# Expert weight split in ascending order, with experts 0 and E-1 left resident and the router columns permuted to match

A Trainium2 kernel in raw Bass, reviewed for correctness before it was run.

## The reference

~~~python
import numpy as np
import jax
import jax.numpy as jnp
def _softmax(x, axis=-1):
    return jax.nn.softmax(x, axis=axis)
def _gelu(x):
    return jax.nn.gelu(x, approximate=True)
def _silu(x):
    return jax.nn.silu(x)
def _sigmoid(x):
    return jax.nn.sigmoid(x)
def _layernorm(x, axis=-1, eps=1e-05):
    m = jnp.mean(x, axis=axis, keepdims=True)
    v = jnp.var(x, axis=axis, keepdims=True)
    return (x - m) / jnp.sqrt(v + eps)
def _scatter_add(tgt, idx, src, axis=0):
    return tgt.at[idx].add(src)
def _segment_sum(src, seg, n):
    return jax.ops.segment_sum(src, seg, n)
kernel_name = 'mk_xattn_ffn_d1_seqx_r4_1d5aa1'
def setup_inputs(seed: int=0):
    np.random.seed(seed)
    _w = jnp.asarray
    def _rec_inputs():
        import jax
        import jax.numpy as jnp
        _rk = jax.random.key(seed)
        x = -0.0003929 + 0.9999 * jax.random.normal(jax.random.fold_in(_rk, 1), (8, 512, 256), jnp.float32)
        _lenS = 512 - jax.random.randint(jax.random.fold_in(_rk, 7), (8,), 0, max(1, 512 // 4) + 1, jnp.int32)
        _lenS2 = 64 - jax.random.randint(jax.random.fold_in(_rk, 8), (8,), 0, max(1, 64 // 4) + 1, jnp.int32)
        _ctx_768P = jax.random.normal(jax.random.fold_in(_rk, 11), (8, 16, 192), jnp.float32)
        _ctx_768c = jax.random.dirichlet(jax.random.fold_in(_rk, 511), 0.3 * jnp.ones((16,), jnp.float32), (8, 64))
        _ctx_768t = jnp.einsum('bsk,bkd->bsd', _ctx_768c, _ctx_768P)
        _ctx_768t = _ctx_768t * jax.lax.rsqrt(jnp.mean(jnp.square(_ctx_768t)) + 1e-12) * 0.953939
        ctx_768 = -0.00055796 + 0.999787 * (_ctx_768t + 0.3 * jax.random.normal(jax.random.fold_in(_rk, 611), (8, 64, 192), jnp.float32))
        return (x, ctx_768)
    x, ctx_768 = _rec_inputs()
    def _L0_xattn_setup():
        import jax, jax.numpy as jnp
        import numpy as np
        IMAGE_DIM = 256
        TEXT_DIM = 192
        NUM_HEADS = 16
        HEAD_DIM = IMAGE_DIM // NUM_HEADS
        key = jax.random.key(seed)
        ks = jax.random.split(key, 14)
        B, N, M = (4, 1024, 128)
        s_img = 1.0 / np.sqrt(IMAGE_DIM)
        s_txt = 1.0 / np.sqrt(TEXT_DIM)
        s_ff = 1.0 / np.sqrt(2 * IMAGE_DIM)
        return {'x': jax.random.normal(ks[0], (B, N, IMAGE_DIM), jnp.float32), 'y': jax.random.normal(ks[1], (B, M, TEXT_DIM), jnp.float32), 'Wq': jax.random.normal(ks[2], (IMAGE_DIM, IMAGE_DIM), jnp.float32) * s_img, 'bq': jax.random.normal(ks[3], (IMAGE_DIM,), jnp.float32) * s_img, 'Wk': jax.random.normal(ks[4], (TEXT_DIM, IMAGE_DIM), jnp.float32) * s_txt, 'bk': jax.random.normal(ks[5], (IMAGE_DIM,), jnp.float32) * s_txt, 'Wv': jax.random.normal(ks[6], (TEXT_DIM, IMAGE_DIM), jnp.float32) * s_txt, 'bv': jax.random.normal(ks[7], (IMAGE_DIM,), jnp.float32) * s_txt, 'W1': jax.random.normal(ks[8], (IMAGE_DIM, 2 * IMAGE_DIM), jnp.float32) * s_img, 'b1': jax.random.normal(ks[9], (2 * IMAGE_DIM,), jnp.float32) * s_img, 'W2': jax.random.normal(ks[10], (2 * IMAGE_DIM, IMAGE_DIM), jnp.float32) * s_ff, 'b2': jax.random.normal(ks[11], (IMAGE_DIM,), jnp.float32) * s_ff}
    _L0_xattn_all = _L0_xattn_setup()
    _L0_xattn_in = {k: v for k, v in _L0_xattn_all.items() if k in ('Wq', 'bq', 'Wk', 'bk', 'Wv', 'bv', 'W1', 'b1', 'W2', 'b2')}
    del _L0_xattn_all
    def _L0_ffn_setup():
        import jax, jax.numpy as jnp
        import numpy as np
        B, S, DIM, FFN, E = (4, 512, 256, 1024, 8)
        key = jax.random.key(seed)
        k0, k1, k2, k3 = jax.random.split(key, 4)
        scale = 0.02
        return {'hidden_states': jax.random.normal(k0, (B, S, DIM), jnp.float32), 'router_w': jax.random.normal(k1, (DIM, E), jnp.float32) * scale, 'router_b': jnp.zeros((E,), jnp.float32), 'w1': jax.random.normal(k2, (E, DIM, 2 * FFN), jnp.float32) * scale, 'w2': jax.random.normal(k3, (E, FFN, DIM), jnp.float32) * scale}
    _L0_ffn_all = _L0_ffn_setup()
    _L0_ffn_in = {k: v for k, v in _L0_ffn_all.items() if k in ('router_w', 'router_b', 'w1', 'w2')}
    del _L0_ffn_all
    return {'x': x, 'ctx_768': ctx_768, 'L0_xattn_Wq': _L0_xattn_in['Wq'], 'L0_xattn_bq': _L0_xattn_in['bq'], 'L0_xattn_Wk': _L0_xattn_in['Wk'], 'L0_xattn_bk': _L0_xattn_in['bk'], 'L0_xattn_Wv': _L0_xattn_in['Wv'], 'L0_xattn_bv': _L0_xattn_in['bv'], 'L0_xattn_W1': _L0_xattn_in['W1'], 'L0_xattn_b1': _L0_xattn_in['b1'], 'L0_xattn_W2': _L0_xattn_in['W2'], 'L0_xattn_b2': _L0_xattn_in['b2'], 'L0_ffn_router_w': _L0_ffn_in['router_w'], 'L0_ffn_router_b': _L0_ffn_in['router_b'], 'L0_ffn_w1': _L0_ffn_in['w1'], 'L0_ffn_w2': _L0_ffn_in['w2']}
def reference(x, ctx_768, L0_xattn_Wq, L0_xattn_bq, L0_xattn_Wk, L0_xattn_bk, L0_xattn_Wv, L0_xattn_bv, L0_xattn_W1, L0_xattn_b1, L0_xattn_W2, L0_xattn_b2, L0_ffn_router_w, L0_ffn_router_b, L0_ffn_w1, L0_ffn_w2):
    import jax
    import jax.numpy as jnp
    def _L0_xattn_ref(x, y, Wq, bq, Wk, bk, Wv, bv, W1, b1, W2, b2):
        import jax, jax.numpy as jnp
        import numpy as np
        IMAGE_DIM = 256
        TEXT_DIM = 192
        NUM_HEADS = 16
        HEAD_DIM = IMAGE_DIM // NUM_HEADS
        B, N, _ = x.shape
        M = y.shape[1]
        q = (x @ Wq + bq).reshape(B, N, NUM_HEADS, HEAD_DIM)
        k = (y @ Wk + bk).reshape(B, M, NUM_HEADS, HEAD_DIM)
        v = (y @ Wv + bv).reshape(B, M, NUM_HEADS, HEAD_DIM)
        scale = 1.0 / np.sqrt(HEAD_DIM)
        scores = jnp.einsum('bnhd,bmhd->bhnm', q, k) * scale
        attn = jax.nn.softmax(scores, axis=-1)
        out = jnp.einsum('bhnm,bmhd->bnhd', attn, v).reshape(B, N, IMAGE_DIM)
        h = jax.nn.relu(out @ W1 + b1)
        return h @ W2 + b2
    def _L0_ffn_ref(hidden_states, router_w, router_b, w1, w2):
        import jax, jax.numpy as jnp
        import numpy as np
        B, S, DIM, FFN, E = (4, 512, 256, 1024, 8)
        b, s, d = hidden_states.shape
        x = hidden_states.reshape(-1, d)
        logits = x @ router_w + router_b
        route = jax.nn.softmax(logits, axis=1)
        max_prob = jnp.max(route, axis=1, keepdims=True)
        max_ind = jnp.argmax(route, axis=1)
        out = jnp.zeros_like(x)
        num_experts = w1.shape[0]
        for e in range(num_experts):
            h = x @ w1[e]
            a, g = jnp.split(h, 2, axis=1)
            y = jax.nn.silu(a) * g @ w2[e]
            out = jnp.where((max_ind == e)[:, None], y, out)
        out = out * max_prob
        return out.reshape(b, s, d)
    x = x + _L0_xattn_ref(_layernorm(x, axis=-1), ctx_768, L0_xattn_Wq, L0_xattn_bq, L0_xattn_Wk, L0_xattn_bk, L0_xattn_Wv, L0_xattn_bv, L0_xattn_W1, L0_xattn_b1, L0_xattn_W2, L0_xattn_b2)
    x = x + _L0_ffn_ref(_layernorm(x, axis=-1), L0_ffn_router_w, L0_ffn_router_b, L0_ffn_w1, L0_ffn_w2)
    return x
_drawn_inputs = setup_inputs
def setup_inputs(seed=0):
    import zlib
    import numpy as np
    out = dict(_drawn_inputs(seed))
    spreads = {'L0_ffn_router_b': (0.0, 0.8)}
    factors = {'L0_xattn_bq': 6.241,
     'L0_xattn_bk': 8.0,
     'L0_ffn_router_w': 8.0,
     'L0_ffn_w1': 8.0,
     'L0_ffn_w2': 8.0}
    for name, (base, spread) in spreads.items():
        noise = np.random.default_rng([zlib.crc32(name.encode()), seed]).standard_normal(out[name].shape)
        drawn = base * np.exp(spread * noise) if base else spread * noise
        out[name] = jnp.asarray(drawn.astype(out[name].dtype))
    for name, factor in factors.items():
        out[name] = (out[name] * factor).astype(out[name].dtype)
    return out
~~~

## The kernel before

This version passed the check below.

Parts that the change does not touch are left out, as marked.

~~~python
from contextlib import ExitStack
import concourse.bass as bass
from concourse import mybir
F32 = mybir.dt.float32
F32R = mybir.dt.float32r
I32 = mybir.dt.int32
U32 = mybir.dt.uint32
ALU = mybir.AluOpType
ACT = mybir.ActivationFunctionType
AX = mybir.AxisListType.X
P = 128
EPS = 1e-5
RSQRT_MAGIC = float(0x5F3759DF)
SOFTMAX_SCALE = 0.25
def xattn_moe_kernel(nc, x, ctx_in, Wq, bq, Wk, bk, Wv, bv, W1, b1, W2, b2, router_w, router_b, w1, w2, out):
    B, S, D = x.shape
    _, M, DT = ctx_in.shape
    HD = 16
    NH = D // HD
    KC = D // P
    HC = NH // KC
    PAIRS = NH // 2
    VW = 2 * HD + 2
    FH = W1.shape[1]
    MC = FH // P
    E = router_w.shape[1]
    F = w2.shape[1]
    FC = F // P
    T = B * S
    NT = T // P
    TPB = S // P
    NST = NT + E - 1
    NSLOT = 3
    RESIDENT = 2
    NB = 3
    GROUPS = NST // NB
    assert NST % NB == 0 and NT % TPB == 0
    SK = HC * M
    DT1 = DT - P
    WQ = 2 * F // 4
    UNIT = KC * WQ + 2 * D
    EXPERT = 4 * 2 * UNIT
    x_rows = x.rearrange("b s d -> (b s) d")
    out_rows = out.rearrange("b s d -> (b s) d")
    ctx_rows = ctx_in.rearrange("b m d -> (b m) d")
    CT = B * M // P
    x2_d = nc.dram_tensor("x2_rows", [T, D], F32).ap()
    xn_d = nc.dram_tensor("x2_normed_rows", [T, D], F32).ap()
    we_d = nc.dram_tensor("split_experts", [E, P, EXPERT], F32).ap()
    with ExitStack() as st:
        def sb(name, shape, dt=F32):
            return st.enter_context(nc.sbuf_tensor(name, shape, dt))
        def sem(name):
            return st.enter_context(nc.semaphore(name))
# ... lines 55 to 58 left out
        score_banks = st.enter_context(nc.psum_tensor("score_banks", [P, 1024], F32))
        bank = [score_banks[:, 0:512], score_banks[:, 512:1024]]
        bank += [st.enter_context(nc.psum_tensor(f"bank{i}", [P, 512], F32)) for i in range(2, 8)]
        SETUP = CT * DT + 2 * B * 2 * M + KC * B * M + 4 * D + MC * D
        VBD = B * PAIRS * VW
        with ExitStack() as early:
            early.enter_context(nc.sbuf_tensor("first_slots", [P, (NSLOT - 1) * EXPERT], F32R))
            setup = early.enter_context(nc.sbuf_tensor("setup", [P, SETUP], F32))
            vbd = early.enter_context(nc.sbuf_tensor("vbd", [P, VBD], F32))
            parts_a = early.enter_context(nc.sbuf_tensor("parts_a", [P, EXPERT - SETUP - VBD], F32R))
        we = sb("we", [P, NSLOT * EXPERT], F32R)
        parts_b = sb("parts_b", [P, NT * P], F32R)
        ident = sb("ident", [P, P])
# ... lines 72 to 75 left out
        token_no = sb("token_no", [P, NT])
        rank_desc = sb("rank_desc", [P, E])
        tile_thr = sb("tile_thr", [P, NT])
        upto = sb("upto", [P, E * E])
# ... lines 80 to 111 left out
        PAD = (NT // 2) * E
# ... lines 113 to 136 left out
        TC = NST + NST % 2
# ... lines 138 to 146 left out
        cum_i = sb("cum_i", [P, E], I32)
        we_raw = [sb("we_raw", [P, UNIT])] + [setup[:, i * UNIT:(i + 1) * UNIT] for i in range(TPB - 1)]
        g_xn = x_ln[0:NB]
        g_x2 = x_res[0:NB]
# ... lines 151 to 157 left out
        o_sb = views(w1a_sb, NB * [D])
        names = """ident_done consts wk_in wv_in ctx_in wq_in w1_in w2_in rw_in bias_in xb2_done
            ctxT_ps ctxT_done k_ps kT_done kbd_done v_ps vbd_done vbd_zero
            ln_step xn_done xyT_ps xyT_done q_ps qh_done q_done sc_ps max_done sub_done exp_done pt_ps pt_done
            pv_ps inv_done attn_done ot_ps ot_done h_ps h_done hh_done hl_done y_ps x2_done yn_done lg_ps
            rt_dve rt_exp rank_ps top_parts slot_part tok_part table_ps tables_done
            w_ready w2a_split unit_h unit_done gT_ps gTh_done gT_done up_ps silu_done hid_done hidT_ps hidTh_done hidT_done down_ps final_done ix_done held""".split()
        s = {n: sem(n) for n in names}
        x_in = [sem(f"x_in{i}") for i in range(TPB)]
        x2_out = [sem(f"x2_out{i}") for i in range(2)]
        yn_out = [sem(f"yn_out{i}") for i in range(2)]
        we_in = [sem(f"we_in{i}") for i in range(NSLOT)]
        raw_in = [sem(f"raw_in{i}") for i in range(TPB)]
        xr_in = [sem(f"xr_in{i}") for i in range(TPB)]
        unit_out = [sem(f"unit_out{i}") for i in range(TPB)]
        gxn_in = [sem(f"gxn_in{i}") for i in range(NB)]
        gx2_in = [sem(f"gx2_in{i}") for i in range(NB)]
        o_out = [sem(f"o_out{i}") for i in range(NB)]
        block = st.enter_context(nc.Block())
        def valid(t):
            return not isinstance(t, int) or 0 <= t < NT
        def steps(eng, step, before={}):
            for c in range(-2, TPB):
                if c in before:
                    before[c]()
                step(0, c)
            with eng.Fori(1, NT // TPB - 1) as k:
                for c in range(TPB):
                    step(k, c)
            for c in range(TPB + 4):
                step(NT // TPB - 1, c)
        def unit_at(k, c):
            slot = 0 if isinstance(k, int) and k == E - 1 else 1
            return slot * EXPERT + c * 2 * UNIT
        def keys_of(compute, b):
            for src, dst in ((kT_h, kbd_h), (kT_l, kbd_l)):
                for a in range(KC):
                    last = compute.tensor_tensor(dst[:, a * SK:(a + 1) * SK].rearrange("p (h m) -> p h m", h=HC),
                                                 src[:, bass.ds(b * M + a * B * M, M)].unsqueeze(1).to_broadcast([P, HC, M]),
                                           head_mask[:].rearrange("p (h m) -> p h m", h=HC), ALU.mult)
            last.then_inc(s["kbd_done"], 1)
        def hold(eng):
            eng.sem_inc(s["held"], 1)
        @block.sync
        def _(sp):
            def load_x(k, c):
                t = TPB * k + c
                sp.dma_start(x_ln[c % TPB][:], x_rows[bass.ds(t * P, P), :]).then_inc(x_in[c % TPB], 16)
            def load_res(k, c):
                t = TPB * k + c
                sp.dma_start(x_res[c % TPB][:], x_rows[bass.ds(t * P, P), :]).then_inc(xr_in[c % TPB], 16)
            for c in range(TPB):
                load_x(0, c)
            load_res(0, 0)
            sp.dma_start(b2_sb[:], b2.rearrange("(a n) -> a n", a=1).to_broadcast([P, D])).then_inc(s["bias_in"], 16)
            def load_raw(k, c):
                raw, done = we_raw[c], raw_in[c]
                e = E - 1 - k
                src1 = w1.rearrange("e (a p) n -> p (e a) n", p=P)
                sp.dma_start(raw[:, 0:KC * WQ].rearrange("p (a n) -> p a n", a=KC),
                             src1[:, bass.ds(e * KC, KC), c * WQ:(c + 1) * WQ]).then_inc(done, 16)
                src2 = w2.rearrange("e (m p) n -> p (e m) n", p=P)
                sp.dma_start(raw[:, KC * WQ:UNIT].rearrange("p (m n) -> p m n", m=2),
                             src2[:, bass.ds(e * FC + 2 * c, 2), :]).then_inc(done, 16)
            load_raw(0, 0)
            load_res(0, 1)
            sp.wait_ge(s["v_ps"], B)
            sp.wait_ge(s["kT_done"], KC + 2)
            for c in range(1, TPB):
                load_raw(0, c)
            def loads(e):
                return len([f for f in range(RESIDENT, e + 1) if f % NSLOT == e % NSLOT])
            def announce(e):
                sp.wait_ge(we_in[e % NSLOT], 16 * TPB * loads(e))
                sp.sem_inc(s["w_ready"], 1)
            def step(k, c):
                t = TPB * k + c
                if valid(t + TPB) and not (isinstance(t, int) and t < 0):
                    sp.wait_ge(s["xn_done"], t + 1)
                    hold(sp)
                    load_x(k + 1, c)
                if valid(t - 1) and valid(t + 1):
                    if valid(t - 3):
                        sp.wait_ge(x2_out[(c + 1) % 2], 16 * (2 * k + (c - 3) // 2 + 1))
                        hold(sp)
                        sp.wait_ge(s["yn_done"], t - 2)
                        hold(sp)
                    load_res(k, c + 1)
                if valid(t - 2):
                    sp.wait_ge(s["unit_done"], t - 1)
                    hold(sp)
                    if valid(t + 2):
                        load_raw(k + (c + 2) // TPB, (c + 2) % TPB)
                    ku, cu = k + (c - 2) // TPB, (c - 2) % TPB
                    if not isinstance(ku, int) or ku < E - 1:
                        cols = slice(EXPERT + cu * 2 * UNIT, EXPERT + (cu + 1) * 2 * UNIT)
                        dst = we_d.rearrange("e p n -> (e p) n")[bass.ds((E - 1 - ku) * P, P), cu * 2 * UNIT:(cu + 1) * 2 * UNIT]
                        sp.dma_start(dst, we[:, cols].bitcast(F32)).then_inc(unit_out[cu], 16)
                if valid(t - 2):
                    u = t - 2
                    sp.wait_ge(s["x2_done"], u + 1)
                    hold(sp)
                    sp.dma_start(x2_d[bass.ds(u * P, P), :], x_res[(c - 2) % TPB][:]).then_inc(x2_out[c % 2], 16)
                    sp.wait_ge(s["yn_done"], u + 1)
                    hold(sp)
                    sp.dma_start(xn_d[bass.ds(u * P, P), :], yn[c % 2][:]).then_inc(yn_out[c % 2], 16)
            steps(sp, step)
            sp.wait_ge(s["tables_done"], 1)
            sp.sem_inc(s["w_ready"], RESIDENT)
            for c in range(TPB):
                sp.wait_ge(unit_out[c], 16 * (E - 1))
            for b in range(NB):
                sp.wait_ge(gx2_in[b], 16)
            for e in range(RESIDENT, E):
                if e > RESIDENT:
                    announce(e - 1)
                if e >= NSLOT:
                    used = sp.value_load(cum_i[0:1, e - NSLOT:e - NSLOT + 1], min_val=0, max_val=NST)
                    sp.wait_ge(s["down_ps"], used + 1)
                    hold(sp)
                sl = e % NSLOT
                for q in range(TPB):
                    if q > 0:
                        sp.wait_ge(we_in[sl], 16 * (TPB * (loads(e) - 1) + q))
                    cols = slice(q * 2 * UNIT, (q + 1) * 2 * UNIT)
                    sp.dma_start(we[:, sl * EXPERT + cols.start:sl * EXPERT + cols.stop].bitcast(F32), we_d[e, :, cols]).then_inc(we_in[sl], 16)
            announce(E - 1)
        @block.tensor
        def _(pe):
            mm = nc.tensor.matmul
            pe.wait_ge(s["ident_done"], 1)
            pe.wait_ge(s["ctx_in"], 16)
            for j in range(CT):
                nc.tensor.transpose(bank[0][:, j * P:(j + 1) * P], ctx_sb[:, j * DT:j * DT + P], ident[:])
                last = nc.tensor.transpose(bank[1][0:DT1, j * P:(j + 1) * P], ctx_sb[:, j * DT + P:(j + 1) * DT], ident[:])
            last.then_inc(s["ctxT_ps"], 1)
            pe.wait_ge(s["ctxT_done"], 2)
            pe.wait_ge(s["wk_in"], 32)
            c0 = ctxT0[:].rearrange("p (b two m) -> p b two m", b=B, two=2)
            c1 = ctxT1[:].rearrange("p (b two m) -> p b two m", b=B, two=2)
            for c in range(KC):
                mm(bank[2 + c][:], wk0_sb[:, c * P:(c + 1) * P], c0[:, :, 0, :], start=True, stop=False)
                mm(bank[2 + c][:], wk1_sb[:, c * P:(c + 1) * P], c1[:, :, 0, :], start=False, stop=True).then_inc(s["k_ps"], 1)
            def values():
                pe.wait_ge(s["wv_in"], 32)
                for b in range(B):
                    if b >= 2:
                        pe.wait_ge(s["vbd_done"], b - 1)
                    dst = bank[6 + b % 2][:, 0:D]
                    mm(dst, ctxT0[:, b * 2 * M:(b + 1) * 2 * M], wv0_sb[:], start=True, stop=False)
                    mm(dst, ctxT1[:, b * 2 * M:(b + 1) * 2 * M], wv1_sb[:], start=False, stop=True).then_inc(s["v_ps"], 1)
            def step(k, c):
                t = TPB * k + c
                if valid(t):
                    pe.wait_ge(s["q_done"], KC * (t + 1))
                    pe.wait_ge(s["kbd_done"], k + c // TPB + 1)
                    if not isinstance(t, int) or t > 0:
                        pe.wait_ge(s["sub_done"], t)
                    for a in range(KC):
                        q_h, q_l = qT_h[:, a * P:(a + 1) * P], qT_l[:, a * P:(a + 1) * P]
                        k_h, k_l = kbd_h[:, a * SK:(a + 1) * SK], kbd_l[:, a * SK:(a + 1) * SK]
                        mm(bank[a][:], q_l, k_h, start=True, stop=False)
                        mm(bank[a][:], q_h, k_l, start=False, stop=False)
                        mm(bank[a][:], q_h, k_h, start=False, stop=True).then_inc(s["sc_ps"], 1)
                u = t - 1
                if isinstance(u, int) and u == 0:
                    pe.wait_ge(s["vbd_done"], B)
                if valid(u):
# ... lines 326 to 359 left out
                u = t + 1
                if isinstance(u, int) and u == 0:
                    pe.wait_ge(s["wq_in"], 16)
                if valid(u):
# ... lines 364 to 370 left out
                if valid(u):
                    pe.wait_ge(s["attn_done"], u + 1)
                    if valid(t + 1) or valid(t - 3):
                        pe.wait_ge(s["xyT_done"], t + 2)
                    for a in range(KC):
# ... lines 376 to 386 left out
                u = t - 1
                if isinstance(u, int) and u == 0:
                    pe.wait_ge(s["w1_in"], 16)
                if valid(u):
                    pe.wait_ge(s["ot_done"], u + 1)
                    if not isinstance(u, int) or u > 0:
                        pe.wait_ge(s["h_done"], MC * u)
                    for m in range(MC):
                        for a in range(KC):
                            last = mm(bank[7][:, m * P:(m + 1) * P], w1a_sb[:, a * FH + m * P:a * FH + (m + 1) * P],
                                      attnT[:, a * P:(a + 1) * P], start=(a == 0), stop=(a == KC - 1))
                    last.then_inc(s["h_ps"], 1)
                u = t - 3
                if isinstance(u, int) and u == 0:
                    pe.wait_ge(s["rw_in"], 16)
                if valid(u):
                    pe.wait_ge(s["xyT_done"], t + 2)
                    if valid(t + 1):
                        pe.wait_ge(s["q_done"], KC * (t + 2))
                    for a in range(KC):
                        last = mm(bank[5][:, bass.ds(u * E + 256, E)], ynT[:, a * P:(a + 1) * P], rw_sb[:, a * E:(a + 1) * E],
                                  start=(a == 0), stop=(a == KC - 1))
                    last.then_inc(s["lg_ps"], 1)
            steps(pe, step, before={0: values})
            pe.wait_ge(s["rt_dve"], ONEHOT)
            mm(bank[6][:, 0:NT * E], before[:], onehot[:], start=True, stop=True)
            mm(bank[7][:, 0:NT * E], ones[:], onehot[:], start=True, stop=True).then_inc(s["rank_ps"], 1)
            pe.wait_ge(s["tok_part"], 3)
            for j in range(NT):
# ... lines 416 to 420 left out
            pe.wait_ge(s["tables_done"], 1)
            pe.sem_inc(s["down_ps"], 1)
            def transposes(i, b, count):
                pe.wait_ge(gxn_in[b], count)
# ... lines 425 to 427 left out
            def up(i, half, off):
                if half == 0:
                    pe.wait_ge(s["gT_done"], i + 1)
                if not isinstance(i, int) or i > 0:
                    pe.wait_ge(s["hid_done"], 2 * i - 1 + half)
                for a in range(KC):
                    x_h, x_l = gT_h[:, a * P:(a + 1) * P], gT_l[:, a * P:(a + 1) * P]
                    for g in range(2):
                        o = (2 * g + half) * 2 * UNIT + a * WQ
                        w_h = we[:, bass.ds(off * EXPERT + o, WQ)]
                        w_l = we[:, bass.ds(off * EXPERT + (o + UNIT), WQ)]
                        dst = bank[2 * half + g][:]
                        mm(dst, x_l, w_h, start=(a == 0), stop=False)
                        mm(dst, x_h, w_l, start=False, stop=False)
                        last = mm(dst, x_h, w_h, start=False, stop=(a == KC - 1))
                last.then_inc(s["up_ps"], 1)
            def hid_T(i, half):
# ... lines 445 to 464 left out
            def expert_of(i):
                return pe.value_load(tile_ei[0:1, bass.ds(i, 1)], min_val=0, max_val=E - 1)
            def body(i, h, b, expert, past):
                off = expert % NSLOT
                up(i, 0, off)
                if past is not None:
                    hid_T(i - 1, 1)
                    down(i - 1, 0, past % NSLOT)
                up(i, 1, off)
                last = isinstance(i, int) and i == NST - 1
                if not last:
                    transposes(i + 1, (b + 1) % NB, 16 * (h + (b + 1) // NB) + 16)
                hid_T(i, 0)
                following = None if last else expert_of(i + 1)
                if past is not None:
                    down(i - 1, 1, past % NSLOT, due=following)
                return following
            def group(h, past):
                expert = expert_of(NB * h)
                for b in range(NB):
                    following = body(NB * h + b, h, b, expert, past)
                    past, expert = expert, following
                return past
            transposes(0, 0, 16)
# ... lines 489 to 494 left out
            down(NST - 1, 1, past % NSLOT)
        @block.scalar
        def _(act):
            act.dma_start(ctx_sb[:].rearrange("p (j d) -> p j d", j=CT), ctx_rows.rearrange("(j p) d -> p j d", p=P)).then_inc(s["ctx_in"], 16)
            act.dma_start(wk0_sb[:], Wk[0:P, :]).then_inc(s["wk_in"], 16)
            act.dma_start(wk1_sb[:], Wk[P:DT, :]).then_inc(s["wk_in"], 16)
            act.dma_start(wv0_sb[:], Wv[0:P, :]).then_inc(s["wv_in"], 16)
            act.dma_start(wv1_sb[:], Wv[P:DT, :]).then_inc(s["wv_in"], 16)
            act.dma_start(bk_sb[:], bk.rearrange("(c p) -> p c", p=P), allow_slow_non_contiguous=True).then_inc(s["bias_in"], 16)
            act.dma_start(bq_sb[:], bq.rearrange("(c p) -> p c", p=P), allow_slow_non_contiguous=True).then_inc(s["bias_in"], 16)
            act.dma_start(b1_sb[:], b1.rearrange("(c p) -> p c", p=P), allow_slow_non_contiguous=True).then_inc(s["bias_in"], 16)
            act.dma_start(bv_sb[:], bv.rearrange("(a n) -> a n", a=1).to_broadcast([P, D])).then_inc(s["bias_in"], 16)
            act.dma_start(rb_sb[:], router_b.rearrange("(a n) -> a n", a=1).to_broadcast([P, E])).then_inc(s["bias_in"], 16)
            act.dma_start(wq_sb[:].rearrange("p (c n) -> p c n", c=KC), Wq.rearrange("(c p) n -> p c n", p=P)).then_inc(s["wq_in"], 16)
            act.dma_start(w1a_sb[:].rearrange("p (c n) -> p c n", c=KC), W1.rearrange("(c p) n -> p c n", p=P)).then_inc(s["w1_in"], 16)
            act.dma_start(w2a_sb[:].rearrange("p (c n) -> p c n", c=MC), W2.rearrange("(c p) n -> p c n", p=P)).then_inc(s["w2_in"], 16)
            act.dma_start(rw_sb[:].rearrange("p (c n) -> p c n", c=KC), router_w.rearrange("(c p) n -> p c n", p=P)).then_inc(s["rw_in"], 16)
            act.wait_ge(s["ctxT_ps"], 1)
            d = ctxT0[:].rearrange("p (b two m) -> p b two m", b=B, two=2)
            v = bank[0][:].rearrange("p (b m) -> p b m", b=B)
            nc.scalar.activation(d[:, :, 0, :], v, ACT.Copy)
            nc.scalar.activation(d[:, :, 1, :], v, ACT.Copy).then_inc(s["ctxT_done"], 1)
            act.wait_ge(s["bias_in"], 16 * 6)
            act.wait_ge(s["k_ps"], KC)
            for a in range(KC):
                nc.scalar.activation(kT_f[:, a * B * M:(a + 1) * B * M], bank[2 + a][:], ACT.Identity,
                                     bias=bk_sb[:, a:a + 1]).then_inc(s["kT_done"], 1)
            def step(k, c):
                t = TPB * k + c
                if valid(t + 1) or valid(t - 3):
                    cols = slice(0 if valid(t + 1) else D, 2 * D if valid(t - 3) else D)
                    act.wait_ge(s["xyT_ps"], t + 2)
                    nc.scalar.activation(xyT[:, cols], bank[4][:, cols], ACT.Copy).then_inc(s["xyT_done"], 1)
                if valid(t):
                    for a in range(2):
# ... lines 530 to 544 left out
                        nc.scalar.activation(probsT[:, a * 512:(a + 1) * 512], bank[2 + a][:], ACT.Copy).then_inc(s["pt_done"], 1)
                if valid(t - 1):
                    act.wait_ge(s["h_ps"], t)
                    for m in range(MC):
                        nc.scalar.activation(hT[:, m * P:(m + 1) * P], bank[7][:, m * P:(m + 1) * P], ACT.Relu,
                                             bias=b1_sb[:, m:m + 1]).then_inc(s["h_done"], 1)
                    act.wait_ge(s["h_done"], MC * t)
                    hold(act)
                    nc.scalar.activation(hT_h[:], hT[:], ACT.Copy).then_inc(s["hh_done"], 1)
                if valid(t):
                    o = unit_at(k, c)
                    act.wait_ge(raw_in[c], 32 * k + 32)
                    if o // EXPERT == 1 and (not isinstance(k, int) or k > 0):
                        act.wait_ge(unit_out[c], 16 * k)
                    hold(act)
                    nc.scalar.activation(we[:, o:o + UNIT], we_raw[c][:], ACT.Copy).then_inc(s["unit_h"], 1)
            steps(act, step)
            act.wait_ge(s["rt_dve"], LG_CENTERED)
            nc.scalar.activation(ex[:], lg[:], ACT.Exp).then_inc(s["rt_exp"], 1)
            def gT_copy(i):
                act.wait_ge(s["gT_ps"], i + 1)
                nc.scalar.activation(gT_h[:], bank[7][:, 0:D], ACT.Copy).then_inc(s["gTh_done"], 1)
            def silu_of(i, half):
                act.wait_ge(s["up_ps"], 2 * i + 1 + half)
                nc.scalar.activation(silu[half][:], bank[2 * half][:], ACT.Silu).then_inc(s["silu_done"], 1)
# ... lines 570 to 572 left out
            def body(i, first=False, last=False):
                if not first:
                    act.wait_ge(s["hid_done"], 2 * i - 1)
                silu_of(i, 0)
                if not first:
                    hidT_copy(i - 1, 1)
                    act.wait_ge(s["hid_done"], 2 * i)
                silu_of(i, 1)
                if not last:
                    gT_copy(i + 1)
                hidT_copy(i, 0)
            gT_copy(0)
            body(0, first=True)
            with act.Fori(1, NST - 1) as i:
                body(i)
            body(NST - 1, last=True)
            hidT_copy(NST - 1, 1)
        @block.vector
        def _(dve):
            V = nc.vector
            dve.wait_ge(s["ctxT_ps"], 1)
            d = ctxT1[:].rearrange("p (b two m) -> p b two m", b=B, two=2)
            v = bank[1][0:DT1, :].rearrange("p (b m) -> p b m", b=B)
            V.tensor_copy(d[:, :, 0, :], v)
            V.tensor_copy(d[:, :, 1, :], v).then_inc(s["ctxT_done"], 1)
            def keys():
                dve.wait_ge(s["kT_done"], KC)
                V.tensor_copy(kT_h[:], kT_f[:]).then_inc(s["kT_done"], 1)
                dve.wait_ge(s["kT_done"], KC + 1)
                V.tensor_tensor(kT_l[:], kT_f[:], kT_h[:], ALU.subtract).then_inc(s["kT_done"], 1)
                dve.wait_ge(s["consts"], 1)
                dve.wait_ge(s["kT_done"], KC + 2)
                keys_of(V, 0)
            def values():
                dve.wait_ge(s["bias_in"], 16 * 6)
                for b in range(B):
                    dve.wait_ge(s["v_ps"], b + 1)
                    for hh in range(2):
                        rows = slice(hh * M, (hh + 1) * M)
                        o = vbd[rows, b * PAIRS * VW:(b + 1) * PAIRS * VW].rearrange("p (q w) -> p q w", w=VW)
                        i0 = bank[6 + b % 2][rows, 0:D].rearrange("p (q w) -> p q w", w=2 * HD)
                        i1 = bv_sb[rows, :].rearrange("p (q w) -> p q w", w=2 * HD)
                        cols = slice(hh * HD, (hh + 1) * HD)
                        last = V.tensor_tensor(o[:, :, cols], i0[:, :, cols], i1[:, :, cols], ALU.add)
                    last.then_inc(s["vbd_done"], 1)
            LN_LINKS = 15
            def low_q(t, a):
# ... lines 620 to 624 left out
            def norm_rows(k, c):
# ... lines 626 to 632 left out
                def link(ins, low=None):
                    ln[0] = ln[0] + 1
                    ins.then_inc(s["ln_step"], 1)
                    if low is not None and low < KC and valid(t + 1):
                        low_q(t + 1, low)
                        if low == 0:
                            hold(dve)
                    dve.wait_ge(s["ln_step"], ln[0])
                V.bn_stats(stat[0][:], src_new if new else src_old).then_inc(s["ln_step"], 1)
                V.bn_stats(stat[1][:], src_old if old else src_new).then_inc(s["ln_step"], 1)
                dve.wait_ge(s["ln_step"], ln[0] + 2)
                hold(dve)
                V.bn_aggr(mean_var[:, 0:2], stat[0][:]).then_inc(s["ln_step"], 1)
                ln[0] = ln[0] + 3
# ... lines 647 to 663 left out
            def step(k, c):
                t = TPB * k + c
                if valid(t):
# ... lines 667 to 670 left out
                    V.tensor_tensor(probs[:].rearrange("p (h m) -> p h m", h=NH), v,
                                    score_max[:].unsqueeze(2).to_broadcast([P, NH, M]), ALU.subtract).then_inc(s["sub_done"], 1)
                if valid(t - 1):
                    dve.wait_ge(s["pv_ps"], t)
# ... lines 675 to 702 left out
            dve.wait_ge(s["lg_ps"], NT)
            dve.wait_ge(s["unit_done"], NT)
            link(V.tensor_tensor(je(lg[:]), je(bank[5][:, 256:512]), over_j(rb_sb[:]), ALU.add))
            link(V.tensor_reduce(r_max[:], je(lg[:]), AX, ALU.max))
# ... lines 707 to 819 left out
        def _(pool):
            G = nc.gpsimd
            cs = s["vbd_zero"]
            G.memset(ident[:], 0.0).then_inc(cs, 1)
            pool.wait_ge(cs, 1)
            G.affine_select(out=ident[:], in_=ident[:], compare_op=ALU.not_equal, fill=1.0, base=0,
                            pattern=[[-1, P]], channel_multiplier=1).then_inc(s["ident_done"], 1)
            G.memset(head_mask[:], 1.0).then_inc(cs, 1)
            G.memset(before[:], 1.0).then_inc(cs, 1)
            G.memset(upto[:], 1.0).then_inc(cs, 1)
            G.memset(ones[:], 1.0).then_inc(cs, 1)
            G.memset(vbd[:], 0.0).then_inc(cs, 1)
            pool.wait_ge(cs, 6)
            hm = head_mask[:].rearrange("p (h m) -> p h m", h=HC)
            G.affine_select(out=hm, in_=hm, compare_op=ALU.is_ge, fill=0.0, base=0,
                            pattern=[[-HD, HC], [0, M]], channel_multiplier=1).then_inc(cs, 1)
            pool.wait_ge(cs, 7)
            G.affine_select(out=hm, in_=hm, compare_op=ALU.is_ge, fill=0.0, base=HD - 1,
                            pattern=[[HD, HC], [0, M]], channel_multiplier=-1).then_inc(cs, 1)
            vb = vbd[:].rearrange("p (n w) -> p n w", w=VW)
            pool.wait_ge(cs, 8)
            G.memset(vb[0:M, :, 2 * HD], 1.0).then_inc(cs, 1)
            pool.wait_ge(cs, 9)
            G.memset(vb[M:2 * M, :, 2 * HD + 1], 1.0).then_inc(cs, 1)
            pool.wait_ge(cs, 10)
            G.affine_select(out=before[:], in_=before[:], compare_op=ALU.is_gt, fill=0.0, base=0,
                            pattern=[[1, P]], channel_multiplier=-1).then_inc(cs, 1)
            ut = upto[:].rearrange("p (e f) -> p e f", e=E)
            G.affine_select(out=ut, in_=ut, compare_op=ALU.is_ge, fill=0.0, base=0,
                            pattern=[[1, E], [-1, E]], channel_multiplier=0).then_inc(cs, 1)
            G.iota(slot_iota[:], [[1, P]], base=0, channel_multiplier=0, allow_small_or_imprecise_dtypes=True).then_inc(cs, 1)
            G.iota(token_no[:], [[P, NT]], base=1, channel_multiplier=1, allow_small_or_imprecise_dtypes=True).then_inc(cs, 1)
            G.iota(tile_thr[:], [[P, NT]], base=0, channel_multiplier=0, allow_small_or_imprecise_dtypes=True).then_inc(cs, 1)
            G.iota(rank_desc[:], [[-1, E]], base=E, channel_multiplier=0, allow_small_or_imprecise_dtypes=True).then_inc(cs, 1)
            pool.wait_ge(cs, 16)
            pool.sem_inc(s["consts"], 1)
            pool.wait_ge(s["bias_in"], 16 * 6)
            pool.wait_ge(s["w2_in"], 16)
            G.tensor_copy(w2a_h[:], w2a_sb[:]).then_inc(s["w2a_split"], 1)
            pool.wait_ge(s["w2a_split"], 1)
            G.tensor_tensor(w2a_l[:], w2a_sb[:], w2a_h[:], ALU.subtract).then_inc(s["w2a_split"], 1)
            pool.wait_ge(s["kT_done"], KC + 2)
            def step(k, c):
                t = TPB * k + c
                if valid(t - 1):
                    pool.wait_ge(s["hh_done"], t)
                    G.tensor_tensor(hT_l[:], hT[:], hT_h[:], ALU.subtract).then_inc(s["hl_done"], 1)
                if c == TPB - 2 and valid(t + 2):
                    pool.wait_ge(s["sc_ps"], 2 * (t + 2))
                    keys_of(G, k + 1)
                if valid(t):
                    r = x_res[c % TPB][:]
                    pool.wait_ge(xr_in[c % TPB], 16 * k + 16)
                    G.tensor_tensor(r, r, b2_sb[:], ALU.add).then_inc(s["xb2_done"], 1)
                for lag in {TPB - 2: (), TPB - 1: (2, 1)}.get(c, (1,)):
                    if valid(t - lag):
                        o = unit_at(k + (c - lag) // TPB, (c - lag) % TPB)
                        w_h, w_l, raw = we[:, o:o + UNIT], we[:, o + UNIT:o + 2 * UNIT], we_raw[(c - lag) % TPB][:]
                        pool.wait_ge(s["unit_h"], t - lag + 1)
                        G.tensor_tensor(w_l, raw, w_h, ALU.subtract).then_inc(s["unit_done"], 1)
            steps(pool, step)
            it = in_tile.rearrange("p (j w i) -> p j w i", j=NT, w=3)
            pool.wait_ge(s["top_parts"], 3)
            for w, top in ((1, top_h), (2, top_l)):
                G.tensor_tensor(it[:, :, w, :], it[:, :, 0, :], top[:].unsqueeze(2).to_broadcast([P, NT, TC]),
                                ALU.mult).then_inc(s["tok_part"], 1)
            pool.wait_ge(s["tables_done"], 1)
            for b in range(2):
                pool.wait_ge(x2_out[b], 16 * (NT // 2))
                pool.wait_ge(yn_out[b], 16 * (NT // 2))
            def index(dst, src, i, n):
                G.tensor_copy(dst[:], src[:, bass.ds(i, 1)]).then_inc(s["ix_done"], 1)
                pool.wait_ge(s["ix_done"], n + 1)
                hold(pool)
            def gather(dst, src_rows, ix, done):
                G.indirect_dma_start(out=dst[:], out_offset=None, in_=src_rows,
                                     in_offset=bass.IndirectOffsetOnAxis(ap=ix[:, 0:1].bitcast(U32), axis=0)).then_inc(done, 16)
            def gather_normed(i, b, n):
                if not isinstance(i, int) or i >= NB:
                    pool.wait_ge(s["gT_ps"], i - NB + 1)
                    hold(pool)
                index(ixg[b], gather_no, i, n)
# ... lines 902 to 905 left out
            def scatter(i, b, n):
                pool.wait_ge(s["final_done"], i + 1)
                hold(pool)
                index(ixs[b], scatter_no, i, n)
                G.indirect_dma_start(out=out_rows, out_offset=bass.IndirectOffsetOnAxis(ap=ixs[b][:, 0:1].bitcast(U32), axis=0),
                                     in_=o_sb[b][:], in_offset=None, bounds_check=T - 1, oob_is_err=False).then_inc(o_out[b], 16)
            AHEAD = 2 * NB - 1
# ... lines 913 to 923 left out
            START = NB + AHEAD
# ... lines 925 to 933 left out
            for b in range(NB):
                pool.wait_ge(o_out[b], 16 * GROUPS)
LG_CENTERED = 3
ONEHOT = 8
_INS = ['x', 'ctx_768', 'L0_xattn_Wq', 'L0_xattn_bq', 'L0_xattn_Wk', 'L0_xattn_bk', 'L0_xattn_Wv', 'L0_xattn_bv',
        'L0_xattn_W1', 'L0_xattn_b1', 'L0_xattn_W2', 'L0_xattn_b2', 'L0_ffn_router_w', 'L0_ffn_router_b', 'L0_ffn_w1',
        'L0_ffn_w2']
def kernel(**inputs):
# ... lines 942 to 947 left out
    for name in _INS:
        a = _np.ascontiguousarray(inputs[name])
        arrays[f"in_{name}_dram"] = a
        args.append(nc.dram_tensor(f"in_{name}_dram", a.shape, _mybir.dt.from_np(a.dtype), kind="ExternalInput").ap())
    args.append(nc.dram_tensor("out_0_dram", (8, 512, 256), _mybir.dt.float32, kind="ExternalOutput").ap())
# ... lines 953 to 956 left out
~~~

## The change

The weight-splitting pipeline of the first phase now handles expert k on trip k instead of expert E-1-k. Expert 0 is split straight into slot 0 and the last expert stays in slot 1, so only experts 1 to E-2 need a round trip through DRAM. The router's weight and bias columns and the tie-break ranks are permuted by `ORDER`, so that the two resident experts take places 0 and 1 and the streamed ones take places 2 to 7. The sync queue also issues the row stores of a tile before the weight traffic of that step.

~~~diff
--- before.py
+++ after.py
@@ -31,8 +31,9 @@
     TPB = S // P
     NST = NT + E - 1
     NSLOT = 3
     RESIDENT = 2
+    ORDER = [(0, 0, 1), (1, E - 1, 1), (2, 1, E - 2)]
     NB = 3
     GROUPS = NST // NB
     assert NST % NB == 0 and NT % TPB == 0
     SK = HC * M
@@ -186,9 +187,9 @@
                     step(k, c)
             for c in range(TPB + 4):
                 step(NT // TPB - 1, c)
         def unit_at(k, c):
-            slot = 0 if isinstance(k, int) and k == E - 1 else 1
+            slot = 0 if isinstance(k, int) and k == 0 else 1
             return slot * EXPERT + c * 2 * UNIT
         def keys_of(compute, b):
             for src, dst in ((kT_h, kbd_h), (kT_l, kbd_l)):
                 for a in range(KC):
@@ -211,9 +212,9 @@
             load_res(0, 0)
             sp.dma_start(b2_sb[:], b2.rearrange("(a n) -> a n", a=1).to_broadcast([P, D])).then_inc(s["bias_in"], 16)
             def load_raw(k, c):
                 raw, done = we_raw[c], raw_in[c]
-                e = E - 1 - k
+                e = k
                 src1 = w1.rearrange("e (a p) n -> p (e a) n", p=P)
                 sp.dma_start(raw[:, 0:KC * WQ].rearrange("p (a n) -> p a n", a=KC),
                              src1[:, bass.ds(e * KC, KC), c * WQ:(c + 1) * WQ]).then_inc(done, 16)
                 src2 = w2.rearrange("e (m p) n -> p (e m) n", p=P)
@@ -243,25 +244,27 @@
                         sp.wait_ge(s["yn_done"], t - 2)
                         hold(sp)
                     load_res(k, c + 1)
                 if valid(t - 2):
-                    sp.wait_ge(s["unit_done"], t - 1)
-                    hold(sp)
-                    if valid(t + 2):
-                        load_raw(k + (c + 2) // TPB, (c + 2) % TPB)
-                    ku, cu = k + (c - 2) // TPB, (c - 2) % TPB
-                    if not isinstance(ku, int) or ku < E - 1:
-                        cols = slice(EXPERT + cu * 2 * UNIT, EXPERT + (cu + 1) * 2 * UNIT)
-                        dst = we_d.rearrange("e p n -> (e p) n")[bass.ds((E - 1 - ku) * P, P), cu * 2 * UNIT:(cu + 1) * 2 * UNIT]
-                        sp.dma_start(dst, we[:, cols].bitcast(F32)).then_inc(unit_out[cu], 16)
-                if valid(t - 2):
                     u = t - 2
                     sp.wait_ge(s["x2_done"], u + 1)
                     hold(sp)
                     sp.dma_start(x2_d[bass.ds(u * P, P), :], x_res[(c - 2) % TPB][:]).then_inc(x2_out[c % 2], 16)
                     sp.wait_ge(s["yn_done"], u + 1)
                     hold(sp)
                     sp.dma_start(xn_d[bass.ds(u * P, P), :], yn[c % 2][:]).then_inc(yn_out[c % 2], 16)
+                if valid(t - 2):
+                    sp.wait_ge(s["unit_done"], t - 1)
+                    hold(sp)
+                    if valid(t + 2):
+                        load_raw(k + (c + 2) // TPB, (c + 2) % TPB)
+                    ku, cu = k + (c - 2) // TPB, (c - 2) % TPB
+                    if isinstance(ku, int) and ku == 0:
+                        sp.sem_inc(unit_out[cu], 16)
+                    elif not isinstance(ku, int) or ku < E - 1:
+                        cols = slice(EXPERT + cu * 2 * UNIT, EXPERT + (cu + 1) * 2 * UNIT)
+                        dst = we_d.rearrange("e p n -> (e p) n")[bass.ds(ku * P, P), cu * 2 * UNIT:(cu + 1) * 2 * UNIT]
+                        sp.dma_start(dst, we[:, cols].bitcast(F32)).then_inc(unit_out[cu], 16)
             steps(sp, step)
             sp.wait_ge(s["tables_done"], 1)
             sp.sem_inc(s["w_ready"], RESIDENT)
             for c in range(TPB):
@@ -279,9 +282,9 @@
                 for q in range(TPB):
                     if q > 0:
                         sp.wait_ge(we_in[sl], 16 * (TPB * (loads(e) - 1) + q))
                     cols = slice(q * 2 * UNIT, (q + 1) * 2 * UNIT)
-                    sp.dma_start(we[:, sl * EXPERT + cols.start:sl * EXPERT + cols.stop].bitcast(F32), we_d[e, :, cols]).then_inc(we_in[sl], 16)
+                    sp.dma_start(we[:, sl * EXPERT + cols.start:sl * EXPERT + cols.stop].bitcast(F32), we_d[e - 1, :, cols]).then_inc(we_in[sl], 16)
             announce(E - 1)
         @block.tensor
         def _(pe):
             mm = nc.tensor.matmul
@@ -397,9 +400,9 @@
                                       attnT[:, a * P:(a + 1) * P], start=(a == 0), stop=(a == KC - 1))
                     last.then_inc(s["h_ps"], 1)
                 u = t - 3
                 if isinstance(u, int) and u == 0:
-                    pe.wait_ge(s["rw_in"], 16)
+                    pe.wait_ge(s["rw_in"], 16 * 3)
                 if valid(u):
                     pe.wait_ge(s["xyT_done"], t + 2)
                     if valid(t + 1):
                         pe.wait_ge(s["q_done"], KC * (t + 2))
@@ -503,19 +506,24 @@
             act.dma_start(bk_sb[:], bk.rearrange("(c p) -> p c", p=P), allow_slow_non_contiguous=True).then_inc(s["bias_in"], 16)
             act.dma_start(bq_sb[:], bq.rearrange("(c p) -> p c", p=P), allow_slow_non_contiguous=True).then_inc(s["bias_in"], 16)
             act.dma_start(b1_sb[:], b1.rearrange("(c p) -> p c", p=P), allow_slow_non_contiguous=True).then_inc(s["bias_in"], 16)
             act.dma_start(bv_sb[:], bv.rearrange("(a n) -> a n", a=1).to_broadcast([P, D])).then_inc(s["bias_in"], 16)
-            act.dma_start(rb_sb[:], router_b.rearrange("(a n) -> a n", a=1).to_broadcast([P, E])).then_inc(s["bias_in"], 16)
+            rb = router_b.rearrange("(a n) -> a n", a=1)
+            for place, expert, n in ORDER:
+                act.dma_start(rb_sb[:, place:place + n], rb[:, expert:expert + n].to_broadcast([P, n])).then_inc(s["bias_in"], 16)
             act.dma_start(wq_sb[:].rearrange("p (c n) -> p c n", c=KC), Wq.rearrange("(c p) n -> p c n", p=P)).then_inc(s["wq_in"], 16)
             act.dma_start(w1a_sb[:].rearrange("p (c n) -> p c n", c=KC), W1.rearrange("(c p) n -> p c n", p=P)).then_inc(s["w1_in"], 16)
             act.dma_start(w2a_sb[:].rearrange("p (c n) -> p c n", c=MC), W2.rearrange("(c p) n -> p c n", p=P)).then_inc(s["w2_in"], 16)
-            act.dma_start(rw_sb[:].rearrange("p (c n) -> p c n", c=KC), router_w.rearrange("(c p) n -> p c n", p=P)).then_inc(s["rw_in"], 16)
+            for place, expert, n in ORDER:
+                act.dma_start(rw_sb[:].rearrange("p (c n) -> p c n", c=KC)[:, :, place:place + n],
+                              router_w.rearrange("(c p) n -> p c n", p=P)[:, :, expert:expert + n],
+                              allow_slow_non_contiguous=True).then_inc(s["rw_in"], 16)
             act.wait_ge(s["ctxT_ps"], 1)
             d = ctxT0[:].rearrange("p (b two m) -> p b two m", b=B, two=2)
             v = bank[0][:].rearrange("p (b m) -> p b m", b=B)
             nc.scalar.activation(d[:, :, 0, :], v, ACT.Copy)
             nc.scalar.activation(d[:, :, 1, :], v, ACT.Copy).then_inc(s["ctxT_done"], 1)
-            act.wait_ge(s["bias_in"], 16 * 6)
+            act.wait_ge(s["bias_in"], 16 * 8)
             act.wait_ge(s["k_ps"], KC)
             for a in range(KC):
                 nc.scalar.activation(kT_f[:, a * B * M:(a + 1) * B * M], bank[2 + a][:], ACT.Identity,
                                      bias=bk_sb[:, a:a + 1]).then_inc(s["kT_done"], 1)
@@ -553,9 +561,9 @@
                     nc.scalar.activation(hT_h[:], hT[:], ACT.Copy).then_inc(s["hh_done"], 1)
                 if valid(t):
                     o = unit_at(k, c)
                     act.wait_ge(raw_in[c], 32 * k + 32)
-                    if o // EXPERT == 1 and (not isinstance(k, int) or k > 0):
+                    if o // EXPERT == 1:
                         act.wait_ge(unit_out[c], 16 * k)
                     hold(act)
                     nc.scalar.activation(we[:, o:o + UNIT], we_raw[c][:], ACT.Copy).then_inc(s["unit_h"], 1)
             steps(act, step)
@@ -603,9 +611,9 @@
                 dve.wait_ge(s["consts"], 1)
                 dve.wait_ge(s["kT_done"], KC + 2)
                 keys_of(V, 0)
             def values():
-                dve.wait_ge(s["bias_in"], 16 * 6)
+                dve.wait_ge(s["bias_in"], 16 * 8)
                 for b in range(B):
                     dve.wait_ge(s["v_ps"], b + 1)
                     for hh in range(2):
                         rows = slice(hh * M, (hh + 1) * M)
@@ -849,12 +857,13 @@
                             pattern=[[1, E], [-1, E]], channel_multiplier=0).then_inc(cs, 1)
             G.iota(slot_iota[:], [[1, P]], base=0, channel_multiplier=0, allow_small_or_imprecise_dtypes=True).then_inc(cs, 1)
             G.iota(token_no[:], [[P, NT]], base=1, channel_multiplier=1, allow_small_or_imprecise_dtypes=True).then_inc(cs, 1)
             G.iota(tile_thr[:], [[P, NT]], base=0, channel_multiplier=0, allow_small_or_imprecise_dtypes=True).then_inc(cs, 1)
-            G.iota(rank_desc[:], [[-1, E]], base=E, channel_multiplier=0, allow_small_or_imprecise_dtypes=True).then_inc(cs, 1)
-            pool.wait_ge(cs, 16)
+            for place, expert, n in ORDER:
+                G.iota(rank_desc[:, place:place + n], [[-1, n]], base=E - expert, channel_multiplier=0, allow_small_or_imprecise_dtypes=True).then_inc(cs, 1)
+            pool.wait_ge(cs, 18)
             pool.sem_inc(s["consts"], 1)
-            pool.wait_ge(s["bias_in"], 16 * 6)
+            pool.wait_ge(s["bias_in"], 16 * 8)
             pool.wait_ge(s["w2_in"], 16)
             G.tensor_copy(w2a_h[:], w2a_sb[:]).then_inc(s["w2a_split"], 1)
             pool.wait_ge(s["w2a_split"], 1)
             G.tensor_tensor(w2a_l[:], w2a_sb[:], w2a_h[:], ALU.subtract).then_inc(s["w2a_split"], 1)
~~~

## The check

The check is the build for the chip, then a run in the instruction-level simulator with its race detector on. The run must end, and the outputs must be finite and agree with the reference within bounds. The ways it can end:

A. it passes
B. a data race: two accesses to the same memory (SBUF, PSUM or DRAM) that nothing orders, a PSUM bank conflict among them
C. a semaphore race: a wait that different increments can meet, or an increment or clear that is not ordered with a wait and can change what the wait sees
D. deadlock or hang: instructions wait on each other for ever, whether the build finds the cycle, the simulator stops, or the run times out
E. NaN or inf turns up in an output or on the way
F. wrong values: finite, but they differ from the reference by more than the check allows
G. a read of memory that was never written or still holds another tile's data, or an access out of bounds
H. the build refuses the kernel: no space, an operand or instruction that the hardware rules do not allow, or a check of the builder such as low-precision accumulation
I. the chip stops the program with an error

## The review, before the run

Numbers: T = 4096, NT = 32, TPB = 4, E = 8, UNIT = 1536 and EXPERT = 12288. `steps` runs k = 0 with a Python int, then `Fori(1, 7)` with a register k, then k = 7 with an int.

**Slot choice against lagged units (least trust).** The slot rule is now `slot = 0 if isinstance(k, int) and k == 0 else 1`. ScalarE calls `unit_at(k, c)` with no lag, so all four units of k = 0 are traced with an int. Their high halves go to slot 0.

GpSimd calls `unit_at(k + (c - lag) // TPB, (c - lag) % TPB)`. Its lags are:
- `step(0, 1)` does unit (0,0).
- `step(0, 2)` does none.
- `step(0, 3)` does units (0,1) and (0,2).
- Unit (0,3) falls to c = 0, lag 1 of the next trip, which is the first trip of the `Fori`.

There the argument is a register expression, k - 1. Its runtime value is 0, but `isinstance` is false and the slot is 1. The instruction `G.tensor_tensor(w_l, raw, w_h, ALU.subtract)` therefore reads `w_h` at slot 1, unit 3. Nothing has written those bytes: `first_slots` has no other view, and ScalarE first writes slot 1 on k = 1. They hold NaN, and the result is NaN.

The low half of slot 0, unit 3 is not written by anyone before expert 0's tiles use it. In `up`, g = 1 and half = 1 select unit 3, and `w_l` at `off * EXPERT + (o + UNIT)` with off = 0 reads that hole. `bank[3]` becomes NaN for every expert-0 tile, and so do those tokens' outputs.

The old rule special-cased k = E-1, which lies in the int epilogue. There the lagged index is an int 6 or 7, so the old version was sound.

**The same boundary on sync.** `ku = k + (c - 2) // TPB` at c = 0 and 1 of the first `Fori` trip is also a register with value 0. The `sem_inc` branch is skipped, and units 2 and 3 of slot 1 are stored to `we_d[0]`. At that point unit 2 is wholly unwritten and unit 3 holds only the NaN low half. `we_d[0]` is never loaded, so this does not reach the result, but it is another read of unwritten bytes.

**Ordering of those accesses.** ScalarE's write of (1,2) or (1,3) waits for `unit_out[c]` at 16, which those DMAs post. The DMA of unit 3 waits for `unit_done` at 4. No race is visible.

**`unit_out` totals.** c = 0 and 1 get one `sem_inc` of 16 plus six DMAs. c = 2 and 3 get seven DMAs. All reach 112 = 16·(E-1), so the final waits and ScalarE's wait at k = 7 are met.

**Sync reordering.** `load_raw` for tile t+2 now follows the `yn_done` wait for tile t-2. Only ScalarE step t+2 waits on that load directly, so no cycle appears. `we_raw` reuse is still guarded by `unit_done`.

**Other counts.**
- `bias_in`: one on sync, four plus three on ScalarE, which is 8. All three visible waits ask for 16·8. The Trainium skill's page "DMA: Bandwidth & Descriptors" says only the full count means the data has landed, and this is the full total.
- `rw_in`: 3 increments, and the wait is 16·3.
- `vbd_zero`: 15 plus 3 is 18.

**Permutation.** Places 0, 1, 2..7 map to experts 0, 7, 1..6. `rank_desc` becomes 8, 1, 7..2, so ties still go to the lowest expert. `we_d[e - 1]` gives place 2 expert 1 and place 7 expert 6. Expert 7 is left in slot 1.

**Build.** The one-column `rb_sb` broadcasts lack `allow_slow_non_contiguous`. This is a small risk.

The failure should be a NaN, either when the GpSimd subtraction runs or in the outputs. A simulator message naming the unwritten read itself is the main alternative.

A 3%, B 3%, C 1%, D 1%, E 53%, F 4%, G 32%, H 3%, I 0%

Forecast: E

## The result

The version read memory that it had not written, or went out of bounds.

~~~text
RuntimeError: Attempt to read data for sbuf tensor we (id: 10) accessed memory that's uninitialized
~~~

## The repair

A later version passed the same check. Against the failing version:

~~~diff
--- before.py
+++ after.py
@@ -176,19 +176,21 @@
         o_out = [sem(f"o_out{i}") for i in range(NB)]
         block = st.enter_context(nc.Block())
         def valid(t):
             return not isinstance(t, int) or 0 <= t < NT
         def steps(eng, step, before={}):
             for c in range(-2, TPB):
                 if c in before:
                     before[c]()
                 step(0, c)
-            with eng.Fori(1, NT // TPB - 1) as k:
+            for c in range(TPB):
+                step(1, c)
+            with eng.Fori(2, NT // TPB - 1) as k:
                 for c in range(TPB):
                     step(k, c)
             for c in range(TPB + 4):
                 step(NT // TPB - 1, c)
         def unit_at(k, c):
             slot = 0 if isinstance(k, int) and k == 0 else 1
             return slot * EXPERT + c * 2 * UNIT
         def keys_of(compute, b):
             for src, dst in ((kT_h, kbd_h), (kT_l, kbd_l)):
~~~

## Why

**The fault.** The slot rule became `slot = 0 if isinstance(k, int) and k == 0 else 1`. It asks whether `k` is a Python int, so it can only recognise trip 0 while the code is traced with an int. In the failing version `steps` traces k = 0 as an int and then opens `with eng.Fori(1, NT // TPB - 1) as k:`, where `k` is a register.

ScalarE calls `unit_at(k, c)` with no lag. All four units of k = 0 are traced with an int, so their high halves go to slot 0.

GpSimd lags. Unit (0,0) is handled at c = 1, and units (0,1) and (0,2) at c = 3. Unit (0,3) falls to c = 0 of the first `Fori` trip, through `unit_at(k + (c - lag) // TPB, (c - lag) % TPB)`. The first argument is then a register expression whose value is 0. `isinstance` is false and the slot is 1. `G.tensor_tensor(w_l, raw, w_h, ALU.subtract)` reads the high half of slot 1, unit 3.

Sync lags by two. At c = 0 and c = 1 of that trip `ku` is also a register of value 0. The branch `if isinstance(ku, int) and ku == 0:` is skipped, and `sp.dma_start(dst, we[:, cols].bitcast(F32))` reads slot 1, units 2 and 3.

**Why those bytes are unwritten.** ScalarE first writes slot 1 for k = 1, after `act.wait_ge(unit_out[c], 16 * k)`, that is 16. For c = 2 and c = 3 those 16 come only from these very DMAs, and the DMA of unit 3 itself waits for `unit_done` at 4, which the GpSimd subtraction posts. So each of these readers touches high-half bytes before any write to them, whatever the timing. `first_slots`, the earlier tensor under slots 0 and 1, is bound to no name.

The message names `we` and uninitialised memory, which fits both readers.

**What is not settled.** The message names no instruction. Whether the GpSimd subtraction or the DMA of unit 2 came first depends on semaphores set in lines left out. The PE's read of the slot 0, unit 3 low half, which nobody has written by then, comes later: the routing waits `dve.wait_ge(s["unit_done"], NT)`.

**The old rule.** Its special trip was k = E-1, traced as an int in the epilogue. The lagged register values 0 to 6 all belonged to slot 1, so the test never met a register at the wrong value.

**The repair.** `for c in range(TPB): step(1, c)` traces trip 1 with an int, so the lagged value 1 - 1 is an int 0. GpSimd then picks slot 0 for unit (0,3), and sync takes `sem_inc` for units 2 and 3. `Fori(2, NT // TPB - 1)` keeps trip 1 from running twice and leaves lagged register values of at least 1. Both changes are needed. This is a cure: slot 0, unit 3 receives a low half computed with its own high half, and no store reads slot 1 before it is written. `unit_out` still totals 16·7 for each c, now one `sem_inc` and six DMAs.

The router permutation, `rank_desc`, the raised `bias_in`, `rw_in` and `vbd_zero` counts, `we_d[e - 1]` and the moved weight block were left alone by the repair, and the check then passed with them in place.

## On a chip

It would do harm on a chip: by the code, the low half of slot 0, unit 3 is not yet written when `up` multiplies by it as `w_l` for expert 0, so leftover SBUF bytes would enter those tokens' outputs. How wrong the numbers would be depends on what the bytes hold, which nothing above shows. The stray DMAs into `we_d[0]` are harmless to the result, since the visible loads start at `we_d[1]`.

## The review in hindsight

The review named the cause and both bad readers, but chose E instead of G. The step that decided the cause was listing which trip handles unit (0,3) and asking what Python type the lagged index has there.

The letter went wrong at "They hold NaN, and the result is NaN." That assumes the simulator lets the read through and reports only the value that comes out. The review itself went on to note what shows that ScalarE cannot have written those bytes: its write waits on `unit_out`. An unwritten read always comes before any NaN computed from it, so a checker that objects to the read stops first.

The review also described the sync DMA as "another read of unwritten bytes". A copy computes nothing, so at that place the unwritten read is the more direct thing to report. Those two observations favoured G over E; the review kept G as "the main alternative" at 32%.

Its other counts agree with the passing repair, which left those lines as they were: `bias_in` 8, `rw_in` 3, `vbd_zero` 18 and `unit_out` 112.

## What to carry to other kernels

When a special case is chosen by `isinstance(k, int)` and moves from the last trip to the first, check every caller that lags. Its index for the special trip can arrive inside the runtime loop as a register, and the test then silently takes the general branch. Check that the trips traced with an int cover every step to which the largest lag carries the special trip, and list each engine's (trip, unit) pair on both sides of the loop's entry. Where such a slip makes a reader touch bytes before any writer, the simulator may name the unwritten read, as it did here, before any NaN is reported.
